# A change to a kernel

A Trainium2 kernel in Tile. Each change is traced through the code before it is run; then its result is given, and at the end why.

## The inputs

The reference program's inputs, by name, type and shape:

~~~text
x: float32 [1250, 512]
src: int32 [41250]
dst: int32 [41250]
L0_gnn_W1_rel: float32 [512, 512]
L0_gnn_b1: float32 [512]
L0_gnn_W1_root: float32 [512, 512]
L0_gnn_W2_rel: float32 [512, 512]
L0_gnn_b2: float32 [512]
L0_gnn_W2_root: float32 [512, 512]
L0_ffn_Wr: float32 [512, 8]
L0_ffn_W1: float32 [8, 512, 256]
L0_ffn_b1: float32 [8, 256]
L0_ffn_W2: float32 [8, 256, 512]
L0_ffn_b2: float32 [8, 512]
~~~

## The kernel

This version passes the check below. Parts that the changes do not touch are left out, as marked.

~~~python
from contextlib import ExitStack
import concourse.bass as bass
import concourse.tile as tile
from concourse import mybir
from concourse.bass import ds
from concourse.masks import make_identity
from concourse._compat import with_exitstack
F32 = mybir.dt.float32
I32 = mybir.dt.int32
BF16 = mybir.dt.bfloat16
AF = mybir.ActivationFunctionType
ALU = mybir.AluOpType
AX = mybir.AxisListType
PSUM = bass.MemoryType.PSUM
DRAM = bass.MemoryType.DRAM
P = 128
NEG = -3.0e38
NEGT = -1.0e30
class InOrder:
    def __init__(self, tc, engine):
        self.tc, self.engine = tc, engine
    def __getattr__(self, name):
        call = getattr(self.engine, name)
        def pinned(*args, **kwargs):
            made = call(*args, **kwargs)
            self.tc.keep_in_program_order(made)
            return made
        return pinned
def fast_gnn(tc, ctx, sh, io, y_d):
    nc = tc.nc
    x, src, dst = io["x"], io["src"], io["dst"]
    ident, ones_row, ones_col = sh["ident"], sh["ones_row"], sh["ones_col"]
    TN, NT = sh["TN"], len(sh["rows"])
    N, D = x.shape
    KC = D // P
# ... lines 36 to 38 left out
    BN, NB, BR = TN, NT, TN + 1
    C = NB * BR
    R = 2
    NR = NB * R
    K0 = 7
    LINES = 6
    TB = 3
    CAPS = (34, 15, 12, 11, 9, 8, 7, 5, 4, 2)
    W = 64
    NBIN = 40
    G = 4
    FRW = max(w for w in range(64, 200) if NE % w == 0)
    NF = NE // FRW
    dram = ctx.enter_context(tc.tile_pool(name="fdram", bufs=1, space=DRAM))
    keep = ctx.enter_context(tc.tile_pool(name="fkeep", bufs=1))
    dve, act, pe, pool, sp = (InOrder(tc, e) for e in (nc.vector, nc.scalar, nc.tensor, nc.gpsimd, nc.sync))
# ... lines 55 to 60 left out
    acc = keep.tile([P, NT, D], F32, name="acc")
    ohs = keep.tile([P, NT, NR * TN], BF16, name="ohs")
    yT = ohs.rearrange("p t n -> p (t n)")[:, :2 * KC * N].bitcast(F32).rearrange("p (c n) -> p c n", c=KC)
    flag_i = keep.tile([1, 1], I32, name="flag_i")
    gctx = ctx.enter_context(ExitStack())
    gw = gctx.enter_context(tc.tile_pool(name="gw", bufs=1))
    gk = gctx.enter_context(tc.tile_pool(name="gwork", bufs=2))
    hp = gctx.enter_context(tc.tile_pool(name="hist", bufs=4))
    small = gctx.enter_context(tc.tile_pool(name="small", bufs=3))
    ps_t = gctx.enter_context(tc.tile_pool(name="ps_t", bufs=2, space=PSUM))
    ps_m = gctx.enter_context(tc.tile_pool(name="ps_m", bufs=2, space=PSUM))
    ps_q = gctx.enter_context(tc.tile_pool(name="ps_q", bufs=2, space=PSUM))
# ... lines 73 to 77 left out
    scratch = hp.tile([P, G * D], F32, name="hb")
# ... lines 79 to 91 left out
    taken = [0]
# ... lines 93 to 97 left out
        part = lent[:, taken[0]:taken[0] + size]
# ... lines 99 to 101 left out
    pool.iota(node, pattern=[[TN, NT]], base=0, channel_multiplier=1,
              allow_small_or_imprecise_dtypes=True)
# ... lines 104 to 110 left out
    pool.iota(iota_w, pattern=[[1, W]], base=0, channel_multiplier=0,
              allow_small_or_imprecise_dtypes=True)
    bins = iota_w[:, :NBIN]
    iota_p = gw.tile([P, 1], F32, name="iota_p")
    pool.iota(iota_p, pattern=[[0, 1]], base=0, channel_multiplier=1,
              allow_small_or_imprecise_dtypes=True)
    top_c = gw.tile([P, NB, R], F32, name="top_c")
    pool.iota(top_c, pattern=[[-BR, NB], [0, R]], base=C, channel_multiplier=0,
              allow_small_or_imprecise_dtypes=True)
    none_c = gw.tile([P, NB, R], F32, name="none_c")
    pool.iota(none_c, pattern=[[-BR, NB], [0, R]], base=C - BN, channel_multiplier=0,
              allow_small_or_imprecise_dtypes=True)
    after = borrowed(TN)
    pool.memset(after, 1.0)
    pool.affine_select(out=after, in_=after, compare_op=ALU.is_equal, fill=0.0, base=-1,
                       pattern=[[-1, TN]], channel_multiplier=1)
# ... lines 127 to 136 left out
    pool.affine_select(out=lower_b, in_=lower_b, compare_op=ALU.is_gt, fill=0.0, base=0,
                       pattern=[[1, TN]], channel_multiplier=-1)
# ... lines 139 to 142 left out
    negrow = gk.tile([P, D], F32, name="line", bufs=LINES)[0:1, :]
    pool.memset(negrow, NEGT)
    zerorow = gk.tile([P, D], F32, name="line", bufs=LINES)[0:1, :]
    pool.memset(zerorow, 0.0)
    xh = gw.tile([P, NT, 3, D], BF16, name="xh")
    negh = gk.tile([P, D], F32, name="line", bufs=LINES)[0:1, :].bitcast(BF16)
# ... lines 149 to 151 left out
    for k in range(3):
        part = negh[:, :D] if k == 0 else negh[:, D:]
# ... lines 154 to 159 left out
    weights = [[None] * 3, [None] * 3]
# ... lines 161 to 169 left out
        weights[layer][2] = wrel
# ... lines 171 to 176 left out
    pfr = ps_m.tile([P, D], F32, name="pm")
# ... lines 178 to 190 left out
    found = hp.tile([P, G * D], F32, name="hb").bitcast(I32)[:, :NT * FRW].rearrange(
        "p (t j) -> p t j", j=FRW)
# ... lines 193 to 207 left out
    shift = gw.tile([P, NT], F32, name="shift")
    def moments(t):
        st = small.tile([P, 6], F32, name="st")
# ... lines 211 to 230 left out
    def turned(rows, dest):
        pt = ps_t.tile([P, KC, P], F32, name="pt")
# ... lines 233 to 240 left out
    def root_part(layer, t):
        wr, br, _ = weights[layer]
        hT = gk.tile([P, KC, TN], F32, name="turn", bufs=3)
# ... lines 244 to 246 left out
        pm = ps_m.tile([P, D], F32, name="pm")
# ... lines 248 to 252 left out
        rt = gk.tile([P, D], F32, name="line", bufs=LINES)
        act.copy(rt[:TN], pm[:TN])
        sp.dma_start(root_d[layer][t * TN:(t + 1) * TN, :], rt[:TN])
    cnt = gw.tile([P, NT], F32, name="cnt")
# ... lines 257 to 285 left out
    pnx = ps_m.tile([P, D], F32, name="pm")
# ... lines 287 to 296 left out
    rest = borrowed(NT, W)
    left = gw.tile([P, NT], F32, name="left")
    def listed(t0, t1):
# ... lines 300 to 304 left out
        cand = hp.tile([P, G * D], F32, name="hb")[:, :NB * TB * W].rearrange(
# ... lines 306 to 320 left out
        for k in range(n):
            t = t0 + k
            pt = ps_t.tile([P, KC, P], F32, name="pt")
# ... lines 324 to 329 left out
        for t, _ in lts:
# ... lines 331 to 353 left out
    def gathers(rows):
        hb = hp.tile([P, G * D], F32, name="hb").rearrange("p (g d) -> p g d", g=G)
        for k, (table, *idx) in enumerate(rows):
            table, idx = (table, idx[0]) if len(idx) == 1 else (table_d[table], late_i[idx[0]][:, idx[1]:idx[1] + 1])
# ... lines 358 to 361 left out
    def wide():
        return gk.tile([P, 2, D], F32, name="wide", bufs=2)
    def merged(hb_g, aw, fresh):
        hb, g = hb_g
# ... lines 366 to 397 left out
        early.append([gathers(rows) for rows in grouped(own(0, t))])
# ... lines 399 to 417 left out
    ptot = ps_m.tile([P, D], F32, name="pm")
    pe.matmul(ptot[:TN, :NBIN], ones_b[:TN, :], cum[:TN, NT, :], start=True, stop=True)
    pos = ps_m.tile([P, D], F32, name="pm")
# ... lines 421 to 430 left out
    at = borrowed(NT, NBIN)
# ... lines 432 to 434 left out
    slot = gw.tile([P, NT], F32, name="slot")
# ... lines 436 to 442 left out
        for other in puts:
# ... lines 444 to 474 left out
    def block_steps(with_own):
        for t in range(NT):
            for b in range(NB):
                pq = ps_q.tile([P, R, D], F32, name="pq")
                for r in range(R):
                    oh = ohs[:BR, t, (b * R + r) * TN:(b * R + r + 1) * TN]
# ... lines 481 to 499 left out
    def first_phase(layer, lead, groups, lists, blocks, done):
        roots = in_turn([root_part(layer, t) for t in range(NT)])
        n_steps, given = NT * NB, 0
        def step():
            nonlocal done, given
# ... lines 505 to 508 left out
            next(blocks)
            done += 1
            while given < done * ROOT_PIECES * NT // n_steps:
                next(roots, None)
                given += 1
            next(blocks)
        while done < lead:
            step()
        for n, (rows, i, fresh, whole) in enumerate(groups):
# ... lines 518 to 522 left out
            if 2 * n > len(groups) and weights[layer][2] is None:
                load_rel(layer)
            hb_g = gathers(rows)
            while done < due:
                step()
            if fresh:
                aw = wide()
            if len(rows) < 4 and fresh:
                dve.tensor_max(aw[:TN, 0, :], hb_g[0][:TN, 0, :], hb_g[0][:TN, 1, :])
                assert len(rows) == 2
# ... lines 533 to 537 left out
        while done < n_steps:
            step()
        for _ in roots:
            pass
    def joined(aw, t):
        folded(aw, aw[:TN, 0, :])
        dve.tensor_max(acc[:TN, t, :], acc[:TN, t, :], aw[:TN, 0, :])
    def own_groups(layer, tiles):
        groups = []
        for t in tiles:
            parts_ = grouped(own(layer, t))
            for k, rows in enumerate(parts_):
                whole = (lambda aw, both, t=t: joined(aw, t)) if k + 1 == len(parts_) else None
                groups.append((rows, None, k == 0, whole))
        return groups
    def late_groups(layer):
        groups = []
        def kept(aw, both, i):
            ao = aw[:, 0, :]
            if both:
                ao = gk.tile([P, D], F32, name="line", bufs=LINES)
                folded(aw, ao[:TN])
            stored(late_d[i * TN:(i + 1) * TN, :], ao)
        for i in range(NT):
            parts_ = [[(layer, i, k) for k in range(CAPS[i])][j:j + G] for j in range(0, CAPS[i], G)]
            for k, rows in enumerate(parts_):
                whole = (lambda aw, both, i=i: kept(aw, both, i)) if k + 1 == len(parts_) else None
                groups.append((rows, i, k == 0, whole))
# ... lines 566 to 571 left out
    def conv(layer, t, agT):
        pm = ps_m.tile([P, D], F32, name="pm")
        for c in range(KC):
            pe.matmul(pm[:TN], agT[:, c, :], weights[layer][2][:, c, :], start=(c == 0), stop=False)
        pe.matmul(pm[:TN], ident[:TN, :TN], ahead.pop(t)[:TN], start=False, stop=True)
        return pm
    def hidden(t, pm):
        row = gk.tile([P, D], F32, name="line", bufs=LINES)
        act.activation(row[:TN], pm[:TN], AF.Relu)
        stored(table_d[1][t * BR:t * BR + BN, :], row)
        fetch_root(0, t + 3)
        yield from parts(t, row[:TN], dve)
    def residual(t, pm):
        xt = gk.tile([P, D], F32, name="line", bufs=LINES)
        sp.dma_start(xt[:TN], x[t * TN:(t + 1) * TN, :])
        fetch_root(1, t + 3)
        yield
        dve.scalar_tensor_tensor(acc[:TN, t, :], pm[:TN], 0.0, xt[:TN], op0=ALU.max, op1=ALU.add)
        moments(t)
        spread(t, t + 1)
        yield
        inverted(t, t + 1)
        yn = gk.tile([P, D], F32, name="line", bufs=LINES)
        normed(t, yn[:TN])
        stored(y_d[t * TN:(t + 1) * TN, :], yn)
# ... lines 597 to 602 stand in the diff
            for g in list(going):
                if next(g, True):
                    going.remove(g)
        def own_rest(t):
            aw = wide()
            for k, rows in enumerate(grouped(own(layer, t))):
                merged(gathers(rows), aw, k == 0)
            joined(aw, t)
        def backs(tiles):
            hb, _ = gathers([(late_d, slot_i[:, t:t + 1]) for t in tiles])
            for k, t in enumerate(tiles):
                dve.tensor_max(acc[:TN, t, :], acc[:TN, t, :], hb[:TN, k, :])
        def turn(t):
            turns[t] = gk.tile([P, KC, TN], F32, name="turn", bufs=3)
            turned(acc[:TN, t, :], turns[t])
        def ended(*tiles):
            for t in tiles:
# ... lines 620 to 623 left out
                g = finish(t, conv(layer, t, turns.pop(t)))
                next(g)
                on()
                going.append(g)
# ... lines 628 to 642 left out
        beside()
# ... lines 644 to 646 left out
        while going:
            on()
    pbad = ps_m.tile([P, D], F32, name="pm")
    pe.matmul(pbad[:1, :1], bads, ones_col, start=True, stop=True)
    dve.tensor_scalar(flag_i, pbad[:1, :1], 1.0, None, op0=ALU.min)
    first_phase(0, 6, late_groups(0) + own_groups(0, range(KEPT, EARLY)), set(),
                block_steps(set(range(KEPT))), 0)
    load_root(1)
    ready_steps = 5
    blocks = block_steps(set())
    def begun():
        for _ in range(2 * ready_steps):
            next(blocks)
    second_phase(0, hidden, begun)
# ... lines 661 to 669 stand in the diff
    ident, ones_row, ones_col = sh["ident"], sh["ones_row"], sh["ones_col"]
    TN, rows = sh["TN"], sh["rows"]
    NT = len(rows)
    N, D = x.shape
    KC = D // P
    NP = NT * P
    LE = src.shape[1]
    NE = P * LE
    EPS = 1e-5
    G = 4
    keep = ctx.enter_context(tc.tile_pool(name="keep", bufs=1))
    dram = ctx.enter_context(tc.tile_pool(name="dram", bufs=1, space=DRAM))
    xs = keep.tile([P, NT, D], F32, name="xs")
    yT = keep.tile([P, KC, N], F32, name="yT")
    gctx = ctx.enter_context(ExitStack())
    keep = gctx.enter_context(tc.tile_pool(name="wkeep", bufs=1))
    lane0 = keep.tile([P, 1], F32, name="lane0")
    nc.gpsimd.iota(lane0, pattern=[[0, 1]], base=0, channel_multiplier=LE,
                   allow_small_or_imprecise_dtypes=True)
    node = keep.tile([P, NT], F32, name="gnode")
    nc.gpsimd.iota(node, pattern=[[P, NT]], base=0, channel_multiplier=1,
                   allow_small_or_imprecise_dtypes=True)
    end_i = keep.tile([P, NT], I32, name="end_i")
    has = keep.tile([P, NT], F32, name="has")
    src_i = keep.tile([P, LE], I32, name="src_i")
    negm = keep.tile([P, LE], F32, name="negm")
    head_i = keep.tile([P, 1], I32, name="head_i")
    m_full = keep.tile([P, KC, P], F32, name="m_full")
    m_cont = keep.tile([P, KC, P], F32, name="m_cont")
    src_d = dram.tile([NE, 1], I32, name="src_d")
    dst_d = dram.tile([NE, 1], I32, name="dst_d")
    src_l = src_d.rearrange("(p j) o -> p (j o)", j=LE)
    dst_l = dst_d.rearrange("(p j) o -> p (j o)", j=LE)
    xn_d = dram.tile([N, D], F32, name="xn_d")
    h1_d = dram.tile([N, D], F32, name="h1_d")
    hist_d = [dram.tile([P, LE, D], F32, name=f"hist{i}_d") for i in range(2)]
    for t in range(NT):
        r = rows[t]
        nc.scalar.dma_start(xs[:r, t, :], x[t * P:t * P + r, :])
    nc.sync.dma_start(src_l, src)
    nc.sync.dma_start(dst_l, dst)
    with tc.tile_pool(name="srt", bufs=1) as sp, tc.tile_pool(name="srt2", bufs=2) as sp2, \
            tc.tile_pool(name="srt_ps", bufs=1, space=PSUM) as pp:
        d_i = sp.tile([P, LE], I32, name="d_i")
        nc.sync.dma_start(d_i, dst)
        pl_i = sp.tile([P, 1], I32, name="pl_i")
# ... lines 716 to 723 left out
        nc.vector.scalar_tensor_tensor(junk[:, 1:], df[:, 1:], 0.0, df[:, :LE - 1],
                                       op0=ALU.add, op1=ALU.is_lt, accum_out=bad[:, 0:1])
        nc.vector.tensor_tensor(bad[:, 1:2], df[:, 0:1], plf, op=ALU.is_lt)
# ... lines 727 to 730 left out
        trips = sp.tile([1, 1], I32, name="trips")
        nc.vector.tensor_scalar(trips, pbad, 1.0, float(LE), op0=ALU.min, op1=ALU.mult)
        n_trips = nc.values_load(trips[0:1, 0:1], min_val=0, max_val=LE)
        ids = sp.tile([P, NP], F32, name="ids")
        nc.gpsimd.iota(ids, pattern=[[1, NP]], base=0, channel_multiplier=0,
                       allow_small_or_imprecise_dtypes=True)
# ... lines 737 to 740 left out
        nc.gpsimd.affine_select(out=lower, in_=lower, compare_op=ALU.is_gt, fill=0.0, base=0,
                                pattern=[[1, P]], channel_multiplier=-1)
        count = sp.tile([P, NP], F32, name="count")
        nc.vector.memset(count, 0.0)
        place = sp.tile([P, NP], F32, name="place")
        pieces = [(c0, min(512, NP - c0)) for c0 in range(0, NP, 512)]
        dst_c = dst.rearrange("p j -> (p j)").rearrange("(c p) -> c p", p=P)
        src_c = src.rearrange("p j -> (p j)").rearrange("(c p) -> c p", p=P)
        def onehot(i):
            dc = sp2.tile([P, 1], I32, name="dc")
# ... lines 751 to 753 left out
            oh = sp2.tile([P, NP], F32, name="oh")
            nc.vector.tensor_scalar(oh, ids, dcf, None, op0=ALU.is_equal)
            return dc, oh
        def columns(oh, lhs, name):
            ps = pp.tile([P, 3, 512], F32, name=name)
            for k, (c0, w) in enumerate(pieces):
                nc.tensor.matmul(ps[:, k, :w], lhs, oh[:, c0:c0 + w], start=True, stop=True)
            return ps.rearrange("p a b -> p (a b)")[:, :NP]
        with tc.For_i(0, n_trips, 1) as i:
            dc, oh = onehot(i)
            tot = columns(oh, ones, "tot")
            nc.vector.tensor_add(count, count, tot)
        nc.vector.tensor_tensor_scan(place, count, count, 0.0, op0=ALU.add, op1=ALU.max)
        nc.vector.tensor_sub(place, place, count)
        with tc.For_i(0, n_trips, 1) as i:
            sc = sp2.tile([P, 1], I32, name="sc")
            nc.scalar.dma_start(sc, src_c[ds(i, 1), :].rearrange("o p -> p o"))
            dc, oh = onehot(i)
            tot = columns(oh, ones, "tot")
            ear = columns(oh, lower, "ear")
            at = sp2.tile([P, NP], F32, name="at")
# ... lines 775 to 786 left out
    with tc.tile_pool(name="seg", bufs=1) as sp, tc.tile_pool(name="seg2", bufs=2) as sp2, \
            tc.tile_pool(name="seg_ps", bufs=2, space=PSUM) as pp:
# ... lines 789 to 826 left out
        lane_i = sp.tile([P, NT], I32, name="lane_i")
# ... lines 828 to 841 left out
        nc.vector.scalar_tensor_tensor(le, lane, float(LE), le, op0=ALU.mult, op1=ALU.add)
        nc.vector.tensor_scalar(end_i, le, -1.0, 0.0, op0=ALU.add, op1=ALU.max)
    small = gctx.enter_context(tc.tile_pool(name="gsmall", bufs=3))
    ps_t = gctx.enter_context(tc.tile_pool(name="gps_t", bufs=2, space=PSUM))
    ps_m = gctx.enter_context(tc.tile_pool(name="gps_m", bufs=3, space=PSUM))
    def normalized(t, dest):
        r = rows[t]
        st = small.tile([P, 6], F32, name="st")
# ... lines 850 to 857 left out
    def transposed(t, rowsap, dest):
        r = rows[t]
        pt = ps_t.tile([P, KC, P], F32, name="pt")
# ... lines 861 to 863 left out
    with tc.tile_pool(name="ggw", bufs=1) as gw, tc.tile_pool(name="ggwork", bufs=2) as gk, \
            tc.tile_pool(name="ghist", bufs=7) as hp:
        weights = []
        for i, (rel, b, root) in enumerate(((io["w1_rel_t"], io["b1"], io["w1_root_t"]), (io["w2_rel_t"], io["b2"], io["w2_root_t"]))):
# ... lines 868 to 873 left out
            weights.append((wroot, brow, wrel))
        rootp = gw.tile([P, NT, D], F32, name="rootp")
        def root_part(layer, t):
            wroot, brow, _ = weights[layer]
            r = rows[t]
            pm = ps_m.tile([P, D], F32, name="pm")
            for c in range(KC):
                nc.tensor.matmul(pm[:r], yT[:, c, t * P:t * P + r], wroot[:, c, :],
                                 start=(c == 0), stop=False)
            nc.tensor.matmul(pm[:r], ones_row[:, :r], brow, start=False, stop=True)
            nc.scalar.copy(rootp[:r, t, :], pm[:r])
        def walk(layer, table):
            hd = hist_d[layer]
            prev = None
            for j0 in range(0, LE, G):
                g = min(G, LE - j0)
                hb = hp.tile([P, G, D], F32, name="hb")
                for k in range(g):
                    j = j0 + k
                    nc.gpsimd.indirect_dma_start(
                        out=hb[:, k, :], out_offset=None, in_=table[:, :],
                        in_offset=bass.IndirectOffsetOnAxis(ap=src_i[:, j:j + 1], axis=0))
# ... lines 896 to 901 left out
        def join(layer, tail):
            flat = hist_d[layer].rearrange("p j d -> (p j) d")
            pt = ps_t.tile([P, KC, P], F32, name="pt")
            for c in range(KC):
                nc.tensor.transpose(pt[:, c, :], tail[:, c * P:(c + 1) * P], ident)
            tt = gk.tile([P, KC * P], F32, name="tt", bufs=1)
            nc.scalar.copy(tt, pt.rearrange("p c n -> p (c n)"))
# ... lines 909 to 915 left out
            pb = ps_t.tile([P, KC, P], F32, name="pt")
            for c in range(KC):
                nc.tensor.transpose(pb[:, c, :], cin[:, c * P:(c + 1) * P], ident)
            hr = gk.tile([P, D], F32, name="hr", bufs=1)
            off = bass.IndirectOffsetOnAxis(ap=head_i[:, 0:1], axis=0)
            nc.gpsimd.indirect_dma_start(out=hr[:, :], out_offset=None, in_=flat, in_offset=off)
            nc.vector.tensor_max(hr, hr, pb.rearrange("p c n -> p (c n)"))
            nc.gpsimd.indirect_dma_start(out=flat, out_offset=off, in_=hr[:, :], in_offset=None)
        def conv(layer, t):
            flat = hist_d[layer].rearrange("p j d -> (p j) d")
            r = rows[t]
            ag = gk.tile([P, D], F32, name="ag", bufs=3)
            nc.gpsimd.indirect_dma_start(
                out=ag[:, :], out_offset=None, in_=flat,
                in_offset=bass.IndirectOffsetOnAxis(ap=end_i[:, t:t + 1], axis=0))
# ... lines 931 to 933 left out
            pm = ps_m.tile([P, D], F32, name="pm")
            for c in range(KC):
                nc.tensor.matmul(pm[:r], agT[:, c, :r], weights[layer][2][:, c, :],
                                 start=(c == 0), stop=(c == KC - 1))
            hs = gk.tile([P, D], F32, name="hs", bufs=3)
            nc.vector.tensor_add(hs[:r], pm[:r], rootp[:r, t, :])
            return hs
        for t in range(NT):
            r = rows[t]
# ... lines 943 to 945 left out
            transposed(t, xn, yT[:, :, t * P:t * P + r])
# ... lines 947 to 949 left out
        for t in range(NT):
            r = rows[t]
# ... lines 952 to 954 left out
            transposed(t, hs, yT[:, :, t * P:t * P + r])
        for t in range(NT):
            root_part(1, t)
        tail = walk(1, h1_d)
        join(1, tail)
        for t in range(NT):
            r = rows[t]
            hs = conv(1, t)
            nc.vector.scalar_tensor_tensor(xs[:r, t, :], hs[:r], 0.0, xs[:r, t, :],
                                           op0=ALU.max, op1=ALU.add)
            yn = gk.tile([P, D], F32, name="xn", bufs=3)
            normalized(t, yn)
            nc.sync.dma_start(y_d[t * P:t * P + r, :], yn[:r])
# ... lines 968 to 1195 stand in the diff
    tc: tile.TileContext,
    x: bass.AP,
    src: bass.AP,
    dst: bass.AP,
    w1_rel_t: bass.AP,
    b1: bass.AP,
    w1_root_t: bass.AP,
    w2_rel_t: bass.AP,
    b2: bass.AP,
    w2_root_t: bass.AP,
    wr: bass.AP,
    fw1: bass.AP,
    fb1_t: bass.AP,
    fw2: bass.AP,
    fb2: bass.AP,
    out: bass.AP,
):
    nc = tc.nc
    N, D = x.shape
    io = {"x": x, "src": src, "dst": dst, "w1_rel_t": w1_rel_t, "b1": b1, "w1_root_t": w1_root_t,
          "w2_rel_t": w2_rel_t, "b2": b2, "w2_root_t": w2_root_t}
    const = ctx.enter_context(tc.tile_pool(name="const", bufs=1))
    dram = ctx.enter_context(tc.tile_pool(name="ydram", bufs=1, space=DRAM))
    y_d = [dram.tile([N, D], F32, name=f"y{i}_d") for i in range(2)]
    ident = const.tile([P, P], F32, name="ident")
    make_identity(nc, ident)
    ones_row = const.tile([1, P], F32, name="ones_row")
    nc.vector.memset(ones_row, 1.0)
    ones_col = const.tile([P, 1], F32, name="ones_col")
    nc.vector.memset(ones_col, 1.0)
    sh = {"ident": ident, "ones_row": ones_row, "ones_col": ones_col,
          "wr": wr, "fw1": fw1, "fb1_t": fb1_t, "fw2": fw2, "fb2": fb2}
    TN = 125
    assert N % TN == 0
    fast = dict(TN=TN, rows=[TN] * (N // TN))
# ... lines 1231 to 1244 stand in the diff
    from concourse.bass_utils import run_bass_kernel_spmd as run
    a = {k: np.asarray(v) for k, v in inputs.items()}
    n, d = a["x"].shape
    n_edges = a["src"].shape[0]
    lanes = -(-n_edges // P)
    pad = P * lanes - n_edges
    def padded(v, fill):
        return np.concatenate([v, np.full((pad,), fill, v.dtype)]).reshape(P, lanes)
    def flipped(w):
        return np.ascontiguousarray(w.T)
    e, f = a["L0_ffn_b1"].shape
    given = {
        "x": a["x"],
        "src": padded(a["src"], 0),
# ... lines 1259 to 1265 left out
        "wr": a["L0_ffn_Wr"],
        "fw1": a["L0_ffn_W1"],
        "fb1_t": flipped(a["L0_ffn_b1"].reshape(e * (f // P), P)),
        "fw2": a["L0_ffn_W2"],
        "fb2": a["L0_ffn_b2"],
# ... lines 1271 to 1273 left out
    for name, v in given.items():
        v = np.ascontiguousarray(v)
        arrays[f"in_{name}"] = v
        args.append(nc.dram_tensor(f"in_{name}", v.shape, mybir.dt.from_np(v.dtype), kind="ExternalInput").ap())
    args.append(nc.dram_tensor("out_0", (n, d), F32, kind="ExternalOutput").ap())
# ... lines 1279 to 1282 left out
~~~

## The check

Each version is built for the chip and then run in the instruction-level simulator with its race detector on. The run must end, and the outputs must be finite and agree with the reference within bounds. A version can fail by a data race, a semaphore race, a deadlock, NaN or inf, wrong values, a read of memory that it has not written, or a refusal by the build. The simulator fills memory that was never written with NaN and refuses most reads of bytes that still belong to an earlier tile. Tile gives a tile its slot at its first write; tiles of one tag take their slots in the order in which the code first writes them, while other ready work may be reordered; a deadlock over slots is found when the kernel is built.

## Change 1, to the kernel above

~~~diff
--- before.py
+++ after.py
@@ -597,6 +597,8 @@
         yield
         turned(yn[:TN], yT[:, :, t * TN:(t + 1) * TN])
         yield
+        head["logits"](t, ps_m.tile([P, D], F32, name="pm"))
+        yield
     def second_phase(layer, finish, beside):
         going, turns = [], {}
         def on():
@@ -661,9 +663,11 @@
     for t in range(3):
         fetch_row(1, t)
     first_phase(1, 10, late_groups(1) + own_groups(1, range(EARLY)), set(range(NT)), blocks, ready_steps)
+    spare = ohs.rearrange("p t n -> p (t n)").bitcast(F32)[:, KC * N:]
+    head = routing_head(tc, sh, spare, yT)
     second_phase(1, residual, lambda: None)
     gctx.close()
-    return acc, yT, flag_i
+    return acc, yT, flag_i, head
 def general_gnn(tc, ctx, sh, io, y_d):
     nc = tc.nc
     x, src, dst = io["x"], io["src"], io["dst"]
@@ -968,228 +972,309 @@
             transposed(t, yn, yT[:, :, t * P:t * P + r])
     gctx.close()
     return xs, yT
-def expert_choice(tc, ctx, sh, xs, yT, y_d, out):
+DENSE = 2
+def pinned(tc):
     nc = tc.nc
-    ident, node_tile, rows = sh["ident"], sh["TN"], sh["rows"]
+    return [InOrder(tc, e) for e in (nc.vector, nc.scalar, nc.tensor, nc.gpsimd, nc.sync)]
+def routing_head(tc, sh, spare, yT):
+    dve, act, pe, pool, sp = pinned(tc)
     wr, fw1, fb1_t, fw2, fb2 = sh["wr"], sh["fw1"], sh["fb1_t"], sh["fw2"], sh["fb2"]
+    E, D, F = fw1.shape
+    KC, FC = D // P, F // P
+    TN, rows = sh["TN"], sh["rows"]
+    NT = len(rows)
+    N = sum(rows)
+    R = P // E
+    taken = 0
+    def take(n, dtype=F32):
+        nonlocal taken
+        words = n if dtype in (F32, I32) else (n + 1) // 2
+        part = spare[:, taken:taken + words]
+        taken += words
+        return part if dtype == F32 else part.bitcast(dtype)[:, :n]
+    head = {}
+    wr_s = take(KC * E).rearrange("p (c e) -> p c e", c=KC)
+    sp.dma_start(wr_s, wr.rearrange("(c p) e -> p c e", p=P))
+    dense = []
+    for e in range(DENSE):
+        w1 = take(KC * F).rearrange("p (c f) -> p c f", c=KC)
+        sp.dma_start(w1, fw1[e].rearrange("(c p) f -> p c f", p=P))
+        w2 = take(FC * D).rearrange("p (c d) -> p c d", c=FC)
+        sp.dma_start(w2, fw2[e].rearrange("(c p) d -> p c d", p=P))
+        dense.append((w1, w2))
+    fb1_s = take(E * FC)
+    sp.dma_start(fb1_s, fb1_t)
+    fb2_s = take(D)
+    dve.memset(fb2_s, 0.0)
+    for e in range(E):
+        sp.dma_start(fb2_s[e * R:e * R + 1, :], fb2[e:e + 1, :])
+    wr_rep = take(KC * P).rearrange("p (c e r) -> p c e r", c=KC, r=R)
+    alike = take(P)
+    pool.memset(alike, 1.0)
+    alike_v = alike.rearrange("p (e r) -> p e r", r=R)
+    pool.affine_select(out=alike_v, in_=alike_v, compare_op=ALU.is_ge, fill=0.0, base=0,
+                       pattern=[[-R, E], [0, R]], channel_multiplier=1)
+    pool.affine_select(out=alike_v, in_=alike_v, compare_op=ALU.is_ge, fill=0.0, base=R - 1,
+                       pattern=[[R, E], [0, R]], channel_multiplier=-1)
+    lane_i = take(1, I32)
+    pool.iota(lane_i, pattern=[[0, 1]], base=0, channel_multiplier=1)
+    cand = take(8, I32)
+    for i, shift in enumerate((26, 22, 18, 14, 10, 6, 2, 0)):
+        dve.tensor_single_scalar(cand[:, i:i + 1], lane_i, R - 1 if shift else 3, op=ALU.bitwise_and)
+        if shift:
+            dve.tensor_single_scalar(cand[:, i:i + 1], cand[:, i:i + 1], shift, op=ALU.logical_shift_left)
+    lanes_b = take(P, BF16)
+    pool.iota(lanes_b, pattern=[[1, P]], base=0, channel_multiplier=0,
+              allow_small_or_imprecise_dtypes=True)
+    lane_f = take(1)
+    pool.iota(lane_f, pattern=[[0, 1]], base=0, channel_multiplier=1,
+              allow_small_or_imprecise_dtypes=True)
+    tile_f = take(NT)
+    pool.iota(tile_f, pattern=[[1, NT]], base=0, channel_multiplier=0,
+              allow_small_or_imprecise_dtypes=True)
+    pay = take(NT * E * 5, BF16).rearrange("p (n k) -> p n k", k=5)
+    pay4 = pay.rearrange("p (t e) k -> p t e k", e=E)
+    dve.tensor_copy(pay[:, :, 0], lane_f[:, 0:1].to_broadcast([P, NT * E]))
+    dve.tensor_copy(pay4[:, :, :, 1], tile_f.unsqueeze(2).to_broadcast([P, NT, E]))
+    for c in range(KC):
+        pool.tensor_copy(wr_rep[:, c], wr_s[:, c].unsqueeze(2).to_broadcast([P, E, R]))
+    tops = take(NT)
+    prob = take(N)
+    def logits(t, pl):
+        r = rows[t]
+        for c in range(KC):
+            pe.matmul(pl[:, :r], wr_rep[:, c].rearrange("p e r -> p (e r)"),
+                      yT[:, c, t * TN:t * TN + r], start=(c == 0), stop=(c == KC - 1))
+        act.copy(prob[:, t * TN:t * TN + r], pl[:, :r])
+        dve.reduce_max(tops[:, t:t + 1], prob[:, t * TN:t * TN + r], axis=AX.X)
+    head.update(fb1_s=fb1_s, fb2_s=fb2_s, alike=alike, cand=cand, lanes_b=lanes_b, pay=pay, prob=prob,
+                tops=tops, dense=dense, logits=logits)
+    return head
+def head_words(sh):
+    E, D, F = sh["fw1"].shape
+    NT, N = len(sh["rows"]), sum(sh["rows"])
+    return (D // P * E + DENSE * 2 * D // P * F + E * (F // P) + D + D + P + 9 + P // 2 + 1 + 2 * NT
+            + NT * E * 5 // 2 + N)
+def expert_choice(tc, ctx, sh, xs, yT, y_d, out, head):
+    nc = tc.nc
+    dve, act, pe, pool, sp = pinned(tc)
+    ident, rows, TN = sh["ident"], sh["rows"], sh["TN"]
+    fw1, fw2 = sh["fw1"], sh["fw2"]
     E, D, F = fw1.shape
     N = out.shape[0]
     KC = D // P
     FC = F // P
-    TN = node_tile
     NT = len(rows)
     CAP = min(512, N)
+    CC = CAP // P
     R = P // E
-    chunks = []
-    step = (N + 2) // 3
-    for c0 in range(0, N, step):
-        chunks.append((c0, min(step, N - c0)))
+    fb1_s, fb2_s, alike, cand = head["fb1_s"], head["fb2_s"], head["alike"], head["cand"]
+    lanes_b, pay, prob = head["lanes_b"], head["pay"], head["prob"]
     rp = ctx.enter_context(tc.tile_pool(name="route", bufs=1))
     rp2 = ctx.enter_context(tc.tile_pool(name="route2", bufs=2))
-    fwp = ctx.enter_context(tc.tile_pool(name="fwp", bufs=2))
+    fwp = ctx.enter_context(tc.tile_pool(name="fwp", bufs=3))
     ps_t = ctx.enter_context(tc.tile_pool(name="fps_t", bufs=2, space=PSUM))
-    ps_m = ctx.enter_context(tc.tile_pool(name="fps_m", bufs=3, space=PSUM))
+    ps_m = ctx.enter_context(tc.tile_pool(name="fps_m", bufs=4, space=PSUM))
     ps_x = ctx.enter_context(tc.tile_pool(name="ps_x", bufs=1, space=PSUM))
-    wr_s = rp.tile([P, KC, E], F32, name="wr_s")
-    nc.sync.dma_start(wr_s, wr.rearrange("(c p) e -> p c e", p=P))
-    wr_rep = rp.tile([P, KC, E, R], F32, name="wr_rep")
-    for c in range(KC):
-        nc.gpsimd.tensor_copy(wr_rep[:, c], wr_s[:, c].unsqueeze(2).to_broadcast([P, E, R]))
-    alike = rp.tile([P, P], F32, name="alike")
-    nc.gpsimd.memset(alike, 1.0)
-    alike_v = alike.rearrange("p (e r) -> p e r", r=R)
-    nc.gpsimd.affine_select(out=alike_v, in_=alike_v, compare_op=ALU.is_ge, fill=0.0, base=0,
-                            pattern=[[-R, E], [0, R]], channel_multiplier=1)
-    nc.gpsimd.affine_select(out=alike_v, in_=alike_v, compare_op=ALU.is_ge, fill=0.0, base=R - 1,
-                            pattern=[[R, E], [0, R]], channel_multiplier=-1)
-    lane_i = rp.tile([P, 1], I32, name="lane_ii")
-    nc.gpsimd.iota(lane_i, pattern=[[0, 1]], base=0, channel_multiplier=1)
-    cand = rp.tile([P, 8], I32, name="rcand")
-    for i, shift in enumerate((26, 22, 18, 14, 10, 6, 2, 0)):
-        nc.vector.tensor_single_scalar(cand[:, i:i + 1], lane_i, R - 1 if shift else 3,
-                                       op=ALU.bitwise_and)
-        if shift:
-            nc.vector.tensor_single_scalar(cand[:, i:i + 1], cand[:, i:i + 1], shift,
-                                           op=ALU.logical_shift_left)
-    lanes_b = rp.tile([P, P], BF16, name="lanes_b")
-    nc.gpsimd.iota(lanes_b, pattern=[[1, P]], base=0, channel_multiplier=0,
-                   allow_small_or_imprecise_dtypes=True)
-    fb1_s = rp.tile([P, E * FC], F32, name="fb1_s")
-    nc.scalar.dma_start(fb1_s, fb1_t)
-    fb2_s = rp.tile([P, D], F32, name="fb2_s")
-    nc.vector.memset(fb2_s, 0.0)
-    for e in range(E):
-        nc.scalar.dma_start(fb2_s[e * R:e * R + 1, :], fb2[e:e + 1, :])
-    prob = rp.tile([P, N], F32, name="prob")
-    sm = rp.tile([P, 12], F32, name="sm")
-    pls = []
-    for k, (c0, w) in enumerate(chunks):
-        pl = ps_m.tile([P, D], F32, name="pm")
-        for c in range(KC):
-            nc.tensor.matmul(pl[:, :w], wr_rep[:, c, :, :].rearrange("p e r -> p (e r)"),
-                             yT[:, c, c0:c0 + w], start=(c == 0), stop=(c == KC - 1))
-        nc.vector.reduce_max(sm[:, k:k + 1], pl[:, :w], axis=AX.X)
-        pls.append(pl)
-    nc.vector.reduce_max(sm[:, 3:4], sm[:, 0:len(chunks)], axis=AX.X)
-    nc.vector.tensor_scalar_mul(sm[:, 4:5], sm[:, 3:4], -1.0)
-    nc.vector.memset(sm[:, 5:8], 0.0)
-    for k, (c0, w) in enumerate(chunks):
-        nc.scalar.activation(prob[:, c0:c0 + w], pls[k][:, :w], AF.Exp, bias=sm[:, 4:5],
-                             accum_out=sm[:, 5 + k:6 + k])
-    nc.vector.reduce_sum(sm[:, 8:9], sm[:, 5:8], axis=AX.X)
-    nc.vector.reciprocal(sm[:, 9:10], sm[:, 8:9])
-    nc.vector.tensor_scalar_mul(prob, prob, sm[:, 9:10])
-    pcol = rp.tile([P, NT, E], F32, name="pcol")
-    nc.vector.memset(pcol, 0.0)
-    def by_token(of, into, only=None):
+    weights = {}
+    def fetch(e):
+        if e < E:
+            w1 = fwp.tile([P, KC, F], F32, name="w1")
+            sp.dma_start(w1, fw1[e].rearrange("(c p) f -> p c f", p=P))
+            w2 = fwp.tile([P, FC, D], F32, name="w2")
+            sp.dma_start(w2, fw2[e].rearrange("(c p) d -> p c d", p=P))
+            weights[e] = (w1, w2)
+    for e in range(DENSE, DENSE + 2):
+        fetch(e)
+    res = [rp.tile([P, NT, D], F32, name=f"res{e}") for e in range(DENSE)]
+    step = (N + 2) // 3
+    chunks = [(c0, min(step, N - c0)) for c0 in range(0, N, step)]
+    def dense_steps():
+        for e in range(DENSE):
+            w1, w2 = head["dense"][e]
+            hT = [rp2.tile([P, KC, CAP], F32, name="yselT").rearrange("p c n -> p (c n)") for f in range(FC)]
+            for c0, w in chunks:
+                for f in range(FC):
+                    ph = ps_m.tile([P, D], F32, name="pm")
+                    for k in range(KC):
+                        pe.matmul(ph[:, :w], w1[:, k, f * P:(f + 1) * P], yT[:, k, c0:c0 + w],
+                                  start=(k == 0), stop=(k == KC - 1))
+                    act.activation(hT[f][:, c0:c0 + w], ph[:, :w], AF.Gelu,
+                                   bias=fb1_s[:, e * FC + f:e * FC + f + 1])
+                    yield
+            for t in range(NT):
+                r = rows[t]
+                po = ps_m.tile([P, D], F32, name="pm")
+                for f in range(FC):
+                    pe.matmul(po[:r], hT[f][:, t * TN:t * TN + r], w2[:, f, :],
+                              start=(f == 0), stop=(f == FC - 1))
+                act.copy(res[e][:r, t, :], po[:r])
+                if t % 2:
+                    yield
+    steps = dense_steps()
+    def beside(n=1):
+        for _ in range(n):
+            next(steps, None)
+    sm = rp.tile([P, 4], F32, name="sm")
+    dve.reduce_max(sm[:, 0:1], head["tops"], axis=AX.X)
+    dve.tensor_scalar_mul(sm[:, 1:2], sm[:, 0:1], -1.0)
+    dve.memset(sm[:, 2:3], 0.0)
+    act.activation(prob, prob, AF.Exp, bias=sm[:, 1:2], accum_out=sm[:, 2:3])
+    beside(2)
+    dve.reciprocal(sm[:, 3:4], sm[:, 2:3])
+    dve.tensor_scalar_mul(prob, prob, sm[:, 3:4])
+    def by_token(of, into, each=lambda: None):
         for t in range(NT):
             r = rows[t]
             pt = ps_t.tile([P, KC, P], F32, name="pt")
-            nc.tensor.transpose(pt[:r, 0, :], of[:, t * TN:t * TN + r], ident)
-            nc.scalar.copy(into[:r, t, :],
-                           pt[:r, 0, :].rearrange("p (e r) -> p e r", r=R)[:, :, 0])
-    by_token(prob, pcol)
-    pay = rp.tile([P, NT * E, 5], BF16, name="pay")
-    pay4 = pay.rearrange("p (t e) k -> p t e k", e=E)
-    lane_f = rp.tile([P, 1], F32, name="lane_f")
-    nc.gpsimd.iota(lane_f, pattern=[[0, 1]], base=0, channel_multiplier=1,
-                   allow_small_or_imprecise_dtypes=True)
-    nc.vector.tensor_copy(pay[:, :, 0], lane_f[:, 0:1].to_broadcast([P, NT * E]))
-    tile_f = rp.tile([P, NT], F32, name="tile_f")
-    nc.gpsimd.iota(tile_f, pattern=[[1, NT]], base=0, channel_multiplier=0,
-                   allow_small_or_imprecise_dtypes=True)
-    nc.vector.tensor_copy(pay4[:, :, :, 1], tile_f.unsqueeze(2).to_broadcast([P, NT, E]))
-    rest = rp.tile([P, NT, E], F32, name="rest")
-    nc.vector.tensor_copy(pay4[:, :, :, 2], pcol)
-    nc.vector.tensor_sub(rest, pcol, pay4[:, :, :, 2])
-    nc.vector.tensor_copy(pay4[:, :, :, 3], rest)
-    nc.vector.tensor_sub(rest, rest, pay4[:, :, :, 3])
-    nc.vector.tensor_copy(pay4[:, :, :, 4], rest)
+            pe.transpose(pt[:r, 0, :], of[:, t * TN:t * TN + r], ident)
+            act.copy(into[:r, t, :], pt[:r, 0, :].rearrange("p (e r) -> p e r", r=R)[:, :, 0])
     base = rp.tile([P, 1], I32, name="base")
-    nc.vector.memset(base, 0)
+    dve.memset(base, 0)
+    pcol = rp.tile([P, NT, E], F32, name="pcol")
+    dve.memset(pcol, 0.0)
+    at = rp.tile([P, NT, E], F32, name="at")
+    dve.memset(at, 0.0)
     jk = rp.tile([P, N], F32, name="jk")
     for i, shift in enumerate((26, 22, 18, 14, 10, 6, 2, 0)):
         last = shift == 0
         bound = rp2.tile([P, 1], I32, name="bound")
-        nc.vector.tensor_tensor(bound, base, cand[:, i:i + 1], op=ALU.bitwise_or)
+        dve.tensor_tensor(bound, base, cand[:, i:i + 1], op=ALU.bitwise_or)
         cnt = rp2.tile([P, 1], F32, name="cnt")
-        nc.vector.tensor_scalar(jk, prob, bound.bitcast(F32), None, op0=ALU.is_ge,
-                                op1=ALU.add, accum_out=cnt)
+        dve.tensor_scalar(jk, prob, bound.bitcast(F32), None, op0=ALU.is_ge,
+                          op1=ALU.add, accum_out=cnt)
         sat = rp2.tile([P, 1], F32, name="sat")
-        nc.vector.tensor_single_scalar(sat, cnt, CAP - 0.5, op=ALU.is_gt)
+        dve.tensor_single_scalar(sat, cnt, CAP - 0.5, op=ALU.is_gt)
         pn = ps_x.tile([P, 1], F32, name="pn")
-        nc.tensor.matmul(pn, alike, sat, start=True, stop=True)
+        pe.matmul(pn, alike, sat, start=True, stop=True)
+        if i == 0:
+            by_token(prob, pcol)
+        else:
+            beside()
         step_i = rp2.tile([P, 1], I32, name="step_i")
         by = 0.25 if last else 1.0
-        nc.vector.tensor_scalar(step_i, pn, by, -1.0, op0=ALU.mult, op1=ALU.add)
+        dve.tensor_scalar(step_i, pn, by, -1.0, op0=ALU.mult, op1=ALU.add)
         if shift:
-            nc.vector.tensor_single_scalar(step_i, step_i, shift, op=ALU.logical_shift_left)
-        nc.vector.tensor_tensor(base, base, step_i, op=ALU.bitwise_or)
+            dve.tensor_single_scalar(step_i, step_i, shift, op=ALU.logical_shift_left)
+        dve.tensor_tensor(base, base, step_i, op=ALU.bitwise_or)
     bar = base.bitcast(F32)
     chosen = rp.tile([P, N], F32, name="chosen")
     place = rp.tile([P, N], F32, name="place")
     room = rp.tile([P, 2], F32, name="room")
-    nc.vector.tensor_scalar(chosen, prob, bar, None, op0=ALU.is_gt, op1=ALU.add,
-                            accum_out=room[:, 0:1])
-    nc.vector.tensor_scalar(room[:, 1:2], room[:, 0:1], -1.0, float(CAP), op0=ALU.mult, op1=ALU.add)
-    nc.vector.tensor_scalar(jk, prob, bar, None, op0=ALU.is_equal)
-    nc.vector.tensor_tensor_scan(place, jk, jk, 0.0, op0=ALU.add, op1=ALU.max)
-    nc.vector.scalar_tensor_tensor(jk, place, room[:, 1:2], jk, op0=ALU.is_le, op1=ALU.mult)
-    nc.vector.tensor_add(chosen, chosen, jk)
-    nc.vector.tensor_tensor_scan(place, chosen, chosen, 0.0, op0=ALU.add, op1=ALU.max)
-    nc.vector.scalar_tensor_tensor(place, place, float(2 * N), chosen, op0=ALU.subtract, op1=ALU.mult)
-    nc.vector.tensor_mul(chosen, chosen, prob)
-    for t in range(NT):
-        r = rows[t]
-        po = ps_m.tile([P, D], F32, name="pm")
-        nc.tensor.matmul(po[:r], chosen[:, t * TN:t * TN + r], fb2_s, start=True, stop=True)
-        nc.vector.tensor_add(xs[:r, t, :], xs[:r, t, :], po[:r])
-        nc.sync.dma_start(out[t * TN:t * TN + r, :], xs[:r, t, :])
-    at = rp.tile([P, NT, E], F32, name="at")
-    nc.vector.memset(at, 0.0)
+    dve.tensor_scalar(chosen, prob, bar, None, op0=ALU.is_gt, op1=ALU.add, accum_out=room[:, 0:1])
+    dve.tensor_scalar(room[:, 1:2], room[:, 0:1], -1.0, float(CAP), op0=ALU.mult, op1=ALU.add)
+    dve.tensor_scalar(jk, prob, bar, None, op0=ALU.is_equal)
+    dve.tensor_tensor_scan(place, jk, jk, 0.0, op0=ALU.add, op1=ALU.max)
+    dve.scalar_tensor_tensor(jk, place, room[:, 1:2], jk, op0=ALU.is_le, op1=ALU.mult)
+    dve.tensor_add(chosen, chosen, jk)
+    dve.tensor_tensor_scan(place, chosen, chosen, 0.0, op0=ALU.add, op1=ALU.max)
+    dve.scalar_tensor_tensor(place, place, float(2 * N), chosen, op0=ALU.subtract, op1=ALU.mult)
+    beside(4)
     by_token(place, at)
-    nc.vector.tensor_scalar_add(at, at, float(2 * N) - 1.0)
-    CC = CAP // P
+    pay4 = pay.rearrange("p (t e) k -> p t e k", e=E)
+    left = rp.tile([P, NT, E], F32, name="left_e")
+    dve.tensor_mul(chosen, chosen, prob)
+    dve.tensor_copy(pay4[:, :, :, 2], pcol)
+    dve.tensor_sub(left, pcol, pay4[:, :, :, 2])
+    dve.tensor_copy(pay4[:, :, :, 3], left)
+    dve.tensor_sub(left, left, pay4[:, :, :, 3])
+    dve.tensor_copy(pay4[:, :, :, 4], left)
+    dve.tensor_scalar_add(at, at, float(2 * N) - 1.0)
     at2 = at.rearrange("p t e -> p (t e)")
+    gate = rp.tile([P, NT, E], F32, name="gate")
+    dve.scalar_tensor_tensor(gate, at, float(N), pcol, op0=ALU.is_lt, op1=ALU.mult)
     col = rp.tile([P, NT * E, CC], F32, name="col")
     acol = rp.tile([P, NT * E], F32, name="acol")
     for k in range(1, CC):
-        nc.vector.tensor_single_scalar(col[:, :, k], at2, k * P - 0.5, op=ALU.is_gt)
-    nc.vector.reduce_sum(acol, col[:, :, 1:], axis=AX.X)
-    nc.vector.scalar_tensor_tensor(at2, acol, float(-P), at2, op0=ALU.mult, op1=ALU.add)
+        dve.tensor_single_scalar(col[:, :, k], at2, k * P - 0.5, op=ALU.is_gt)
+    dve.reduce_sum(acol, col[:, :, 1:], axis=AX.X)
+    dve.scalar_tensor_tensor(at2, acol, float(-P), at2, op0=ALU.mult, op1=ALU.add)
     pays = rp.tile([P, NT, E, CC, 5], BF16, name="pays")
     paysv = pays.rearrange("p t e c k -> p (t e) c k")
     for k in range(CC):
-        nc.vector.tensor_single_scalar(col[:, :, k], acol, float(k), op=ALU.is_equal)
-        nc.vector.tensor_mul(paysv[:, :, k, :], pay,
-                             col[:, :, k].unsqueeze(2).to_broadcast([P, NT * E, 5]))
+        dve.tensor_single_scalar(col[:, :, k], acol, float(k), op=ALU.is_equal)
+        dve.tensor_mul(paysv[:, :, k, :], pay, col[:, :, k].unsqueeze(2).to_broadcast([P, NT * E, 5]))
     def listed(e):
         pi = ps_x.tile([P, CC * 5], F32, name="pi")
         for t in range(NT):
             oh = rp2.tile([P, P], BF16, name="oh", bufs=4)
-            nc.vector.tensor_scalar(oh, lanes_b, at[:, t, e:e + 1], None, op0=ALU.is_equal)
-            nc.tensor.matmul(pi, oh, pays[:, t, e, :, :].rearrange("p c k -> p (c k)"),
-                             start=(t == 0), stop=(t == NT - 1))
+            dve.tensor_scalar(oh, lanes_b, at[:, t, e:e + 1], None, op0=ALU.is_equal)
+            pe.matmul(pi, oh, pays[:, t, e, :, :].rearrange("p c k -> p (c k)"),
+                      start=(t == 0), stop=(t == NT - 1))
         got = rp2.tile([P, CC, 5], F32, name="got")
-        nc.vector.tensor_copy(got.rearrange("p c k -> p (c k)"), pi)
+        dve.tensor_copy(got.rearrange("p c k -> p (c k)"), pi)
         idx = rp2.tile([P, CC], I32, name="idx", bufs=3)
-        nc.vector.scalar_tensor_tensor(idx, got[:, :, 1], float(TN), got[:, :, 0],
-                                       op0=ALU.mult, op1=ALU.add)
+        dve.scalar_tensor_tensor(idx, got[:, :, 1], float(TN), got[:, :, 0], op0=ALU.mult, op1=ALU.add)
         val = rp2.tile([P, CC], F32, name="val", bufs=3)
-        nc.vector.tensor_add(val, got[:, :, 2], got[:, :, 3])
-        nc.vector.tensor_add(val, val, got[:, :, 4])
+        dve.tensor_add(val, got[:, :, 2], got[:, :, 3])
+        dve.tensor_add(val, val, got[:, :, 4])
         return idx, val
     def gathered(idx):
         ysel = rp2.tile([P, CC, D], F32, name="ysel")
         for c in range(CC):
-            nc.gpsimd.indirect_dma_start(
+            pool.indirect_dma_start(
                 out=ysel[:, c, :], out_offset=None, in_=y_d[:, :],
                 in_offset=bass.IndirectOffsetOnAxis(ap=idx[:, c:c + 1], axis=0))
         return ysel
+    def own_row(t):
+        r = rows[t]
+        po = ps_m.tile([P, D], F32, name="pm")
+        pe.matmul(po[:r], chosen[:, t * TN:t * TN + r], fb2_s, start=True, stop=True)
+        dve.tensor_add(xs[:r, t, :], xs[:r, t, :], po[:r])
+        for e in range(DENSE):
+            dve.scalar_tensor_tensor(xs[:r, t, :], res[e][:r, t, :], gate[:r, t, e:e + 1], xs[:r, t, :],
+                                     op0=ALU.mult, op1=ALU.add)
+        sp.dma_start(out[t * TN:t * TN + r, :], xs[:r, t, :])
+    adds = [[] for _ in range(E)]
     def expert(e, idx, val, ysel):
-        w1 = fwp.tile([P, KC, F], F32, name="w1")
-        nc.sync.dma_start(w1, fw1[e].rearrange("(c p) f -> p c f", p=P))
-        w2 = fwp.tile([P, FC, D], F32, name="w2")
-        nc.sync.dma_start(w2, fw2[e].rearrange("(c p) d -> p c d", p=P))
+        w1, w2 = weights.pop(e)
         yselT = rp2.tile([P, KC, CAP], F32, name="yselT")
         for c in range(CC):
             pt = ps_t.tile([P, KC, P], F32, name="pt")
             for k in range(KC):
-                nc.tensor.transpose(pt[:, k, :], ysel[:, c, k * P:(k + 1) * P], ident)
-            nc.scalar.copy(yselT[:, :, c * P:(c + 1) * P], pt)
+                pe.transpose(pt[:, k, :], ysel[:, c, k * P:(k + 1) * P], ident)
+            act.copy(yselT[:, :, c * P:(c + 1) * P], pt)
+        fetch(e + 2)
         hT = rp2.tile([P, FC, CAP], F32, name="hT")
         for f in range(FC):
             ph = ps_m.tile([P, D], F32, name="pm")
             for k in range(KC):
-                nc.tensor.matmul(ph[:, :CAP], w1[:, k, f * P:(f + 1) * P], yselT[:, k, :],
-                                 start=(k == 0), stop=(k == KC - 1))
-            nc.scalar.activation(hT[:, f, :], ph[:, :CAP], AF.Gelu,
-                                 bias=fb1_s[:, e * FC + f:e * FC + f + 1])
+                pe.matmul(ph[:, :CAP], w1[:, k, f * P:(f + 1) * P], yselT[:, k, :],
+                          start=(k == 0), stop=(k == KC - 1))
+            act.activation(hT[:, f, :], ph[:, :CAP], AF.Gelu,
+                           bias=fb1_s[:, e * FC + f:e * FC + f + 1])
+        yield
         for c in range(CC):
             po = ps_m.tile([P, D], F32, name="pm")
             for f in range(FC):
-                nc.tensor.matmul(po, hT[:, f, c * P:(c + 1) * P], w2[:, f, :],
-                                 start=(f == 0), stop=(f == FC - 1))
+                pe.matmul(po, hT[:, f, c * P:(c + 1) * P], w2[:, f, :],
+                          start=(f == 0), stop=(f == FC - 1))
             oo = rp2.tile([P, D], F32, name="oo", bufs=4)
-            nc.vector.tensor_scalar_mul(oo, po, val[:, c:c + 1])
-            add = nc.gpsimd.indirect_dma_start(
+            dve.tensor_scalar_mul(oo, po, val[:, c:c + 1])
+            add = pool.indirect_dma_start(
                 out=out[:, :], out_offset=bass.IndirectOffsetOnAxis(ap=idx[:, c:c + 1], axis=0),
                 in_=oo[:, :], in_offset=None, compute_op=ALU.add)
             adds[e].append(add.ins)
             for other in adds[e][:-1]:
                 tc.declare_no_dep(add.ins, other, reason="distinct rows")
-            for other in (adds[e - 1] if e else []):
+            for other in adds[e - 1]:
                 tc.add_manual_dep(add.ins, other.name, mybir.DependencyInfo(
                     mybir.DependencyClass.Sync, mybir.DependencyReason.DATA), reason="same rows")
-    adds = [[] for _ in range(E)]
-    made = listed(0)
+        yield
+    made = listed(DENSE)
     ysel = gathered(made[0])
-    for e in range(E):
-        now, made_now = ysel, made
+    beside(2 * len(chunks) * FC + NT)
+    for t in range(NT):
+        own_row(t)
+    for e in range(DENSE, E):
+        work = expert(e, *made, ysel)
         if e + 1 < E:
-            made = listed(e + 1)
-            ysel = gathered(made[0])
-        expert(e, *made_now, now)
+            nxt = listed(e + 1)
+            ysel_n = gathered(nxt[0])
+        next(work)
+        next(work)
+        if e + 1 < E:
+            made, ysel = nxt, ysel_n
 @with_exitstack
 def gnn_expert_choice_kernel(
     ctx: ExitStack,
@@ -1231,14 +1316,20 @@
     wide = dict(TN=P, rows=[min(P, N - t * P) for t in range((N + P - 1) // P)])
     flags = const.tile([1, 1], I32, name="flags")
     with ExitStack() as st:
-        xs, yT, flag_i = fast_gnn(tc, st, {**sh, **fast}, io, y_d[0])
+        xs, yT, flag_i, head = fast_gnn(tc, st, {**sh, **fast}, io, y_d[0])
         nc.vector.tensor_copy(flags, flag_i)
-        expert_choice(tc, st, {**sh, **fast}, xs, yT, y_d[0], out)
+        expert_choice(tc, st, {**sh, **fast}, xs, yT, y_d[0], out, head)
     n_again = nc.values_load(flags[0:1, 0:1], min_val=0, max_val=1)
     with tc.For_i(0, n_again, 1):
         with ExitStack() as st:
             xs, yT = general_gnn(tc, st, {**sh, **wide}, io, y_d[1])
-            expert_choice(tc, st, {**sh, **wide}, xs, yT, y_d[1], out)
+            both = {**sh, **wide}
+            spool = st.enter_context(tc.tile_pool(name="spare", bufs=1))
+            head = routing_head(tc, both, spool.tile([P, head_words(both)], F32, name="spare"), yT)
+            with tc.tile_pool(name="lps", bufs=2, space=PSUM) as lps:
+                for t in range(len(both["rows"])):
+                    head["logits"](t, lps.tile([P, D], F32, name="pl"))
+            expert_choice(tc, st, both, xs, yT, y_d[1], out, head)
 def kernel(**inputs):
     import numpy as np
     import concourse.bacc as bacc
~~~

### Trace

1. The diff in order.
- `residual`: one more stage after `turned`: `head["logits"](t, ps_m.tile([P, D], F32, name="pm"))` and a `yield`. Touches tag `pm` of `ps_m` (bufs=2), `yT`, `prob`, `tops`.
- End of `fast_gnn`: `spare` is the part of `ohs` behind `yT`; `routing_head` runs before `second_phase(1, ...)`; `head` is returned.
- `routing_head` and `head_words`: router and two experts' weights, constants, `prob` and `tops` move into `spare`; engines are wrapped by `InOrder`.
- `expert_choice`: experts 0 and 1 run densely into `res` and join through `gate`; weight fetch runs two ahead (`fwp` bufs=3), `ps_m` has 4 buffers, experts become generators, order is pinned.
- Kernel body: `head` is passed on; the general path allocates its own `spare` and an `lps` PSUM pool.

2. Sizes. `CAPS` has 10 entries and is indexed by `range(NT)`, so NT = 10 and N = 1250 fit. `hb` holds `G * D` words and lends `NB*TB*W` = 1920, and a `pm` tile of D words must fit one 512-word bank, so D = 512, KC = 4. Shifts of 4 bits with `R - 1` suggest R = 16, E = 8. The two-buffer `yselT` list of FC tiles suggests FC = 2, F = 256.

3. Does `spare` hold the head? `ohs` is 10·20·125 = 25000 BF16, or 12500 words; `yT` takes 5000, leaving 7500. The `take` calls sum to 32 + 4096 + 16 + 512 + 512 + 128 + 9 + 64 + 1 + 20 + 200 + 1250 = 6840. It fits, and `head_words` gives the same sum.

4. Are the one-hots in `ohs` still read when `spare` is written? `block_steps` reads them through `ohs`, and `first_phase(1, ...)` drains with `while done < n_steps` before `routing_head` is called. The new writes go through views of the same tile, so write-after-read dependencies are recorded. `yT` ends exactly at word 5000, where `spare` starts.

5. Names: `residual` closes over `head`, assigned before `second_phase(1, residual, ...)` calls it. `logits` reads `wr_rep` and the `yT` slice, both written earlier; `prob` and `tops` are written for all ten tiles before `expert_choice` reads them. These close.

6. The PSUM slots of tag `pm` in the second phase. Who is live when the logits tile is first written? `ended` does `g = finish(t, conv(layer, t, turns.pop(t)))`, `next(g)`, `on()`, `going.append(g)`. `conv` writes one `pm`. The first `next` of `residual` loads `xt`, fetches a root row and yields, without reading `pm`. The read is in the second stage: `dve.scalar_tensor_tensor(acc[:TN, t, :], pm[:TN], ...)`. The third stage is `inverted`/`normed`/`stored`, the fourth `turned`, the fifth the new logits.

7. First trips, with the printed calls only.
- Tile 0: conv writes pm(0); `going` is empty at `on()`, then g0 is appended.
- Tile 1: conv writes pm(1), filling both slots; `on()` gives g0 its second stage, which reads pm(0).
- Tile 2: conv takes pm(0)'s slot; `on()` gives g0 stage 3, g1 stage 2, which reads pm(1).
- Tile 3: conv takes pm(1)'s slot; `on()` gives g0 stage 4, g1 stage 3, g2 stage 2, which reads pm(2).
- Tile 4: conv takes pm(2)'s slot. Live now are pm(3) and pm(4). `on()` walks `list(going)` oldest first, so g0 runs stage 5 before g3 runs stage 2.

Two buffers exactly sufficed for the old code.

8. At tile 4, the logits matmul of tile 0 needs a slot. pm(3) is released only by g3's `scalar_tensor_tensor`, and pm(4) by g4's, later still. Could that read go ahead of the logits? The matmul may wait on PE while DVE goes on, so DVE's order decides.

9. DVE's order: `logits` ends with `dve.reduce_max(tops[:, t:t + 1], prob[...])`, needing `act.copy(prob[...], pl[:, :r])`, which needs the logits matmul. In the code this `reduce_max` for tile 0 stands before g3's `scalar_tensor_tensor`. Both go through `InOrder`, whose `pinned` calls `self.tc.keep_in_program_order(made)`; the head makes its own wrappers, but over the same engine and `tc`. The Trainium skill's page on PSUM also says the VectorE queue is strict FIFO. So the read of pm(3) cannot overtake.

The cycle: logits matmul(0) waits for pm(3)'s slot; that waits for the read by g3; that stands behind `reduce_max(0)`; that waits for `act.copy(0)`; that waits for logits matmul(0).

10. Can another advance break it? A call of `on()` between conv(3)'s `going.append` and conv(4) would let g3 read pm(3) first. Lines 620 to 623 and 628 to 642 are left out and could hold one; the printed lines do not. A middle trip (u = 7) has the same shape: pm(6) and pm(7) live, g3 at logits. The final drain `while going: on()` is gentler: after tile 9, the first `on()` has g5 at its fifth stage first with only pm(9) live, so a slot is free. The trouble is in the steady loop.

11. Remaining places: SBUF in the fast path, 32-byte rounding: const 1088, `flag_i` 32, `acc` 20480, `ohs` 50016, `route` 62208 (`res` 40960, three N-rows 15072, `pays` 3200, rest 2976), `route2` 50816 (`yselT` 16384, `ysel` 16384, `hT` 8192, `oo` 8192, small 1664), `fwp` 24576. The total is 209216 bytes against about 212,800, so the printed tiles fit by about 3,600. The general path swaps `ohs` for `yT` and a 27360-byte `spare` and is smaller.

12. PSUM in `expert_choice`: 2 (`fps_t`) + 4 (`fps_m`) + 2 (`pn`, `pi`) = 8 banks, after `gctx.close()`; `lps` is closed before it too.

13. Values: unchosen rows have `at` = 2499, above N, so `gate` masks them; chosen lie in 0..511. `gate` is formed before `at2` loses its block offset. `beside(2 * len(chunks) * FC + NT)` gives 22 steps, against 2·(6 + 5) in all, so `res` is complete before `own_row`. `adds[1]` is empty for e = 2, legal. The dense `hT` writes cover all 1250 columns before use.

14. Forecast: the one serious finding is the third live `pm` tile. With the printed stages it arises on every schedule at the fifth tile of the second phase, because DVE order is pinned, and a slot deadlock is detected at build. The remaining doubt is an unseen `on()` in the left-out lines; the nearest other risk is the tight SBUF sum, which closes.

Verdict before the run: it deadlocks (chance of passing: 25 in 100).

### Result

The version deadlocked.

~~~text
DeadlockException: Deadlock detected!
Tile hb_5000 (needed by I-5003, InstDMACopy from kernel.py::25) is waiting for a slot of tag 'hb' (without tag= or offset=, a tile's tag is its name) of pool 'hist' (bufs=4); all of that tag's slots are held by hb_4868, hb_4882, hb_4972, hb_4986.
Tile pm_4800 (needed by I-4801, InstMatmult from kernel.py::25) is waiting for a slot of tag 'pm' (without tag= or offset=, a tile's tag is its name) of pool 'ps_m' (bufs=2); all of that tag's slots are held by pm_4731, pm_4790.
If the tiles on a line above must be live at the same time, raise bufs= for their tag or give some of them another tag.
  line 1370, in kernel: with tile.TileContext(nc) as tc:
~~~

## Trying a fix

Steps 6 to 9 found it: pm_4800, written by I-4801, is tile 0's logits tile; pm_4731 and pm_4790 are pm(3) and pm(4). The hb numbers are later, so hb_5000 likely waits behind the same DVE order. Logits need PSUM outside tag pm; pq is idle then.

~~~diff
--- before.py
+++ after.py
@@ -598,5 +598,5 @@
         turned(yn[:TN], yT[:, :, t * TN:(t + 1) * TN])
         yield
-        head["logits"](t, ps_m.tile([P, D], F32, name="pm"))
+        head["logits"](t, ps_q.tile([P, R, D], F32, name="pq")[:, 0, :])
         yield
     def second_phase(layer, finish, beside):
~~~

Each logits tile waits only for the act.copy of an earlier pq tile, while pm returns to its old pattern. The blocks are drained before second_phase(1), so pq is free. Shape and tag match the existing ones: ps_t 2, ps_m 2 and ps_q 4 banks still make 8. The remaining risk is a fault that the build stop hid, in the dense experts or the new general path. Chance of passing: 80 in 100.

The patched version passed the check.

The pass confirms the cycle over `pm` and bears out the reading of the `hb` line as its consequence; the patched version was not run on a chip. The patch cures the fault and keeps the overlap. "waits only for the act.copy of an earlier pq tile" is not shown for the first two logits tiles: they follow pq tiles of `block_steps`, whose readers stand in left-out lines, so that part of the patch rests on lines not printed. A logits tile uses 125 of the 1024 columns of its borrowed pq tile.

## Why change 1 failed

A tag whose slots are all held can serve a new tile only if the last use of some held tile does not stand, in pinned order, behind work that needs that new tile. The rule comes from the code (`bufs=2`, `InOrder`) and the message. Before the change, no stage after the second took a `pm` tile, so each second-stage read freed a slot for a later `conv`.

On a chip. The build stops while the instructions are being ordered, so no program exists and nothing reaches a chip.

The trace in hindsight. The forecast was right, by the real cause: step 7 counts the slots and step 9 closes the cycle. One false aside stands in step 10: "after tile 9, the first `on()` has g5 at its fifth stage". By step 7's count g5 reaches the fifth stage inside tile 9's own `on()`, with pm(8) and pm(9) live; the first drain call has g6 there, with pm(9) live.

Steps 3, 11 and 13 recount correctly: 6840 words, 209216 bytes, 22 steps. Step 2 inferred E and F. Step 10 left open an extra `on()` in lines left out; the deadlock settles that nothing there breaks the cycle. The trace did not foresee the `hb` line. It named no second fault, and the patched version passed without one showing in the check.

To carry over. When a stage is added to interleaved generators and takes a tile of a tag already in use, count the live tiles at the steady trip where old and new stages meet. Then check whether the read that frees a slot is pinned behind work that depends on the new tile.
